# A change to a kernel

A Trainium2 kernel in raw Bass. Each change is traced through the code before it is run; then its result is given, and at the end why.

## The kernel

This version passes the check below. Parts that the changes do not touch are left out, as marked.

~~~python
import numpy as np
import concourse.bass as bass
from concourse import mybir
from contextlib import ExitStack, nullcontext
F32 = mybir.dt.float32
I32 = mybir.dt.int32
U32 = mybir.dt.uint32
ALU = mybir.AluOpType
ACT = mybir.ActivationFunctionType
AX = mybir.AxisListType
B, S, D, KX = 8, 112, 256, 375
H, HD = 16, 16
F, E = 1024, 8
C = D // 128
FC = F // 128
FEED = [((0, 1), 33.06), ((2, 3), 37.07), ((4, 5), 42.71), ((6,), 47.72), ((7,), 51.24)]
FN = max(len(batches) for batches, _ in FEED) * S
KP, KC = 125, 3
HG = 4
NG = H // HG
# ... lines 21 to 28 stand in the diff
RS, RP, RO = 4, 2, 2
EPS = 1e-5
FAR = 4096.0
RT = 4
PIECES = [FC * len(batches) * S // 448 for batches, _ in FEED]
FIRST_PIECE = [sum(PIECES[:q]) for q in range(len(FEED) + 1)]
SELF_AT = 384
COLS = dict(b1=0, b2=2, b3=4, cqb=6, ckb=8, cvb=10, sqb=12, skb=14, svb=16, fib=18, cog=26, cobe=28,
            sog=30, sobe=32, gamma=34, beta=50, moeb1=66, cent=130)
NCOLS = 146
# ... lines 39 to 44 left out
LAG = 8
# ... lines 46 to 147 left out
    last = max(at + SHIFT.get((stage, i), 0) for at, stage, i in due if stage == "rk")
    due += [(last + lag, stage, u) for stage, lags in HEAD.items() for u, lag in enumerate(lags)]
    due = [(at + SHIFT.get((stage, i), 0), stage, i) for at, stage, i in due]
    order, count = [], {}
    for _, stage, _ in sorted(due, key=lambda d: d[0]):
# ... lines 153 to 160 left out
    count, before = 0, {}
# ... lines 162 to 168 left out
PT, _ = number({"as": 1, "at": 1, "ct": 1, "st": 1, "pr": 1, "f1": 1})
COPIED, _ = number({"at": 1, "ct": 1, "st": 1, "pr": 1})
SCORED, _ = number({"qk": 1})
OPENED, N_NORM = number(dict(ay=1, cy=1, sy=1, f2=1, zf=1))
FINISHED, _ = number(dict(ab=1, cb=1, sb=1, zf=1, zb=1))
FINISHES = dict(ay="ab", cy="cb", sy="sb", f2="zf", zf="zb")
PROBS, _ = number({"as": 1, "cm": 1, "sm": HG})
NEGMAX, _ = number({"as": 1, "sm": 1})
RECIPS, _ = number({"cn": 1, "sn": 1})
# ... lines 178 to 184 stand in the diff
            return ctx.enter_context(nc.sbuf_tensor(name, shape, dt))
        def sem(name):
            return ctx.enter_context(nc.semaphore(name))
        MOE_WORDS = E * 2 * C * F
# ... lines 189 to 195 left out
        def ring(words, shape, n=2):
# ... lines 197 to 234 left out
        zero = arena[:, top[0] - 2 * XW:top[0]].rearrange("p (r w) -> p r w", r=2)
        fo_sb = take(FC * D).rearrange("p (f d) -> p f d", f=FC)
        spread = take(len(ROWS) * D).rearrange("p (r d) -> p r d", r=len(ROWS))
        R = {name: spread[0:S, i] for i, name in enumerate(ROWS)}
        row_bias = {"c": v_bias[:, 0], "s": v_bias[:, 1]}
        W = {name: (wA, wC, wS)[i // 4][:, i % 4] for i, name in enumerate(WEIGHTS)}
        moe_w = arena[:, 0:MOE_WORDS].rearrange("p (e w) -> p e w", e=E)
        words = MOE_WORDS // E
        assert first_end >= words and cross_end >= 5 * words and self_end >= MOE_WORDS and E * D <= C * F, (first_end, cross_end, self_end)
        late = [MOE_WORDS]
        def take_late(words):
            late[0] += words
            assert late[0] <= ARENA
            return arena[:, late[0] - words:late[0]]
        b2_sb = take_late(E * D).rearrange("p (e d) -> p e d", e=E)
# ... lines 250 to 256 stand in the diff
        done_T = x3T.rearrange("p c n -> p (c n)")
        xs_early = done_T[:, 0:XW]
        xsn_early = done_T[:, XW:XW + D]
        sel = [done_T[0:S, k:k + 128] for k in (XW + D, B * S + 2 * D)]
        xsn_late = done_T[0:S, B * S:B * S + 2 * D].rearrange("p (u d) -> p u d", u=LATE)
        slots = spread[0:S, 0, 0:128]
        assert XW + D + 128 <= (B - LATE) * S and 2 * D + 128 <= (B - LATE) * S
        xrows = sb("xrows", [128, B, XW])
        x1 = xrows[:, :, 0:D]
        consts = sb("consts", [128, NCOLS])
        ident = sb("ident", [128, 128])
# ... lines 268 to 281 left out
        token = sb("token", [128, B])
# ... lines 283 to 293 left out
        spare = sb("spare", [128, 2, B])
        past = sb("past", [128, B])
# ... lines 296 to 311 stand in the diff
        pt_bank = [ctx.enter_context(nc.psum_tensor(f"bank_pt{i}", [128, 512], F32)) for i in range(RP)]
        out_bank = [ctx.enter_context(nc.psum_tensor(f"bank_out{i}", [128, 512], F32)) for i in range(RO)]
        bank = [*score_bank, *pt_bank, *out_bank]
        def col(name, i=0, p=128):
            return consts[0:p, COLS[name] + i:COLS[name] + i + 1]
        w_first, w_second, w_third, w_cross, w_out, w_self, w_ffn = [sem(n) for n in "w_first w_second w_third w_cross w_out w_self w_ffn".split()]
        consts_in, b4_in, cob_in, rows_in, v_bias_in, x_first_in, x_second_in, x_early_in, x_late_in, xrow_first_in, xrow_in, zero_in, moe_b2_in = [sem(n) for n in (
            "consts_in", "b4_in", "cob_in", "rows_in", "v_bias_in", "x_first_in", "x_second_in", "x_early_in", "x_late_in", "xrow_first_in", "xrow_in", "zero_in", "moe_b2_in")]
        ctx_in, mask_in = (sem("ctx_in0"), sem("ctx_in1")), (sem("mask_in0"), sem("mask_in1"))
        setup, setup_dve, pool_setup, biases_added = sem("setup"), sem("setup_dve"), sem("pool_setup"), sem("biases_added")
        (out_full, out_free, score_full, pt_full, pt_free, scores_masked, negmax_ready, probs_ready, recips_ready, recips_spread,
         stats_ready, vareps_ready, rstd_ready, norm_done, resid_ready, x1_biased, hidden_ready,
         dve_chain, pool_chain) = [sem(n) for n in (
            "out_full out_free score_full pt_full pt_free scores_masked negmax_ready probs_ready recips_ready recips_spread "
# ... lines 326 to 341 stand in the diff
            stage = stage_of_pt[n]
            if stage[0] == "f1":
                return hidden_ready, HIDDEN[stage] + 1
            return (probs_ready, PROBS[stage] + 1) if stage[0] == "as" else (pt_free, COPIED[stage] + 1)
        def scores_read(n, b):
            return [(scores_masked, n * HG + b + 1)] * (n < GROUPS) + [(probs_ready, PROBS["sm", n - LAG] + b + 1) for _ in range(n >= LAG)]
        def pieces(i):
            q = next(q for q in range(len(FEED)) if i < FIRST_PIECE[q + 1])
            batches, per = FEED[q][0], FC // PIECES[q]
# ... lines 351 to 353 left out
        def halves(i):
            return [(kind, h, at) for kind, h, at in (("c", i, 0), ("s", i - LAG // 2, S)) if 0 <= h < C * B]
# ... lines 356 to 368 stand in the diff
            sp.dma_start(wA[:, 0:1], weights[:, 0:1]).then_inc(w_first, 16)
            sp.dma_start(wA[:, 1:2], weights[:, 1:2]).then_inc(w_second, 16)
            sp.dma_start(consts[:, :], cols).then_inc(consts_in, 16)
            sp.dma_start(xT_sb[:, 1:2], xT[:, 1:2]).then_inc(x_second_in, 16)
            sp.dma_start(wA[:, 2:4], weights[:, 2:4]).then_inc(w_third, 16)
            sp.dma_start(xT_sb[:, 2:4], xT[:, 2:4]).then_inc(x_early_in, 16)
            sp.dma_start(R["b4"], rows[:, 0:D].to_broadcast([S, D])).then_inc(b4_in, 16)
            sp.dma_start(resid[0:S, 0:4], xrow[:, 0:4]).then_inc(xrow_first_in, 16)
            for u in range(B):
                if u >= 2:
                    sp.wait_ge(out_full, 1 + max(OUT["ck", C * (u - 1) - 1], OUT["cv", KC * (u - 1) - 1]))
                sp.dma_start(context[:, u % 2], ctxT[u]).then_inc(ctx_in[u % 2], 16)
                if u >= 2:
                    sp.wait_ge(scores_masked, H * (u - 1))
                sp.dma_start(masks[0:S, u % 2], mask[u:u + 1].to_broadcast([S, KX])).then_inc(mask_in[u % 2], 16)
                if u == 0:
                    sp.dma_start(xT_sb[:, 4:8], xT[:, 4:8]).then_inc(x_late_in, 16)
                    sp.dma_start(resid[0:S, 4:8], xrow[:, 4:8]).then_inc(xrow_in, 16)
                if u == 1:
                    sp.wait_ge(out_free, OUT["ax", 0] + 1)
                    sp.dma_start(wC[:, 3:4], weights[:, 7:8]).then_inc(w_out, 16)
                    sp.dma_start(wS, weights[:, 8:12]).then_inc(w_self, 16)
                if u == 2:
                    sp.wait_ge(setup, SETUP)
                    for t in range(TILES):
                        dst = x_slots[t * 128:(t + 1) * 128, :] if t < E else x_more[(t - E) * 128:(t - E + 1) * 128, :]
                        sp.dma_start(dst, zero[:, t % 2]).then_inc(zero_in, 16)
                if u == 3:
                    sp.dma_start(fi_sb, fi).then_inc(w_ffn, 16)
                    sp.dma_start(fo_sb, fo).then_inc(w_ffn, 16)
                if u == B - 2:
                    sp.wait_ge(out_free, OUT["ax", B - 1] + 1)
                    sp.dma_start(moe_w[:, 0], moe[0]).then_inc(moe_in[0], 16)
            sp.wait_ge(out_free, OUT["cy", B - 1] + 1)
            for e in range(1, 5):
                sp.dma_start(moe_w[:, e], moe[e]).then_inc(moe_in[e], 16)
            sp.wait_ge(out_free, OUT["sy", B - 1] + 1)
            for e in range(5, E):
                sp.dma_start(moe_w[:, e], moe[e]).then_inc(moe_in[e], 16)
            sp.wait_ge(scattered, 16 * (B - LATE))
            sp.wait_ge(hidden_ready, EARLY_PIECES)
            sp.dma_start(xs_early, x_slots[0:128, :]).then_inc(early_in, 16)
            sp.wait_ge(hidden_ready, FIRST_PIECE[-1])
            sp.dma_start(b2_sb.rearrange("p e d -> p (e d)"), b2rows.to_broadcast([128, E * D])).then_inc(moe_b2_in, 16)
            sp.wait_ge(out_free, N_OUT)
# ... lines 414 to 427 stand in the diff
            def out_slot(n):
                if n >= RO:
# ... lines 430 to 459 left out
            for stage, i in STEPS:
# ... lines 461 to 508 left out
                elif stage in ("cy", "sy"):
                    src, w, h = (OTc, "co", C * i + 1) if kind == "c" else (OTs, "so", C * i + 1 + LAG // 2)
# ... lines 511 to 577 left out
                elif stage == "pv":
                    dst = out_slot(slot)
                    for kind, h, at in halves(i):
# ... lines 581 to 585 left out
                        for p in range(2):
                            for c in range(kc):
                                for j in range(HG):
                                    cols = ((m * HG + j) * 3 + p) * HD
# ... lines 590 to 633 left out
                elif stage == "se":
# ... lines 635 to 638 left out
                    if i == LATE - 1:
                        last.then_inc(t_xT_full, 1)
                for n in range(WARM.get((stage, i), 0)):
                    if n == 0:
                        pe.wait_ge(probs_ready, PROBS["sm", GROUPS - 1] + HG)
                    mm(bank[0][:, 0:128], ident[:, :], ident[:, :], start=True, stop=True)
# ... lines 645 to 675 stand in the diff
                        pe.wait_ge(t_normed, j + 1)
                        if j >= 2:
                            pe.wait_ge(t_xT_ready, j - 1)
                        for c in range(C):
                            last = nc.tensor.transpose(bank[4 + j % 2][:, c * 128:(c + 1) * 128],
                                                       xsn[:, j % 2, c * 128:(c + 1) * 128], ident[:, :])
                        last.then_inc(t_xT_full, 1)
                with when_used(pe, used, t):
                    if t == 1:
# ... lines 685 to 695 stand in the diff
            v = nc.vector
            chain = [0]
            def link(ins):
# ... lines 699 to 703 left out
            v.reduce_sum(qhead[:, :], ident[:, :].rearrange("p (h d) -> p h d", d=HD), axis=AX.X).then_inc(setup_dve, 1)
            dve.wait_ge(setup_dve, 1)
            v.reduce_sum(qmask[:, :], qhead[:, :].rearrange("p (r h) -> p h r", h=2), axis=AX.X).then_inc(setup_dve, 1)
# ... lines 707 to 741 left out
            for stage, i in STEPS:
                kind, slot = stage[0], OUT.get((stage, i))
                if stage == "aqk":
                    if i >= 2:
                        dve.wait_ge(pt_full, PT["as", i - 2] + 1)
                    src = full(slot)
                    for m in range(C):
                        last = v.tensor_scalar(QTa[:, i % 2, m], src[:, m * S:(m + 1) * S], col("b1", m), 1.0 / D ** 0.5, ALU.add, ALU.mult)
                    last.then_inc(out_free, 1)
                    add_bias(KTa[:, i % 2], full(slot + 1), "b2").then_inc(out_free, 1)
                elif stage in ("cq", "sqk"):
                    if i >= 2:
                        dve.wait_ge(score_full, SCORED["qk", NG * (i - 1) - 1 + (LAG if kind == "s" else 0)] + 1)
                    qz, bias = (qzC, "cqb") if kind == "c" else (qzS, "sqb")
                    src = full(slot)
# ... lines 757 to 783 left out
                elif stage == "pv":
                    src = full(slot)
# ... lines 786 to 796 left out
                elif stage in ("ay", "cy", "sy", "f2"):
                    k = open_norm(stage, i)
                    src = full(slot)
# ... lines 800 to 818 left out
                elif stage in ("ax", "zx"):
# ... lines 820 to 823 left out
                    src = full(slot)
                    dst = x1T[:, i % 4] if kind == "a" else x5T[:, i % 2]
                    v.tensor_copy(dst, src[:, 0:2 * S].rearrange("p (c s) -> p c s", c=C)).then_inc(out_free, 1)
                elif stage in ("cx", "sx"):
# ... lines 828 to 831 left out
                    src = full(slot)
# ... lines 833 to 886 left out
                elif stage == "sc":
                    src, k = full(slot), OPENED["zf", i]
# ... lines 889 to 912 left out
                elif stage == "rk":
                    src = full(slot)
# ... lines 915 to 927 left out
                elif stage == "en":
                    dve.wait_ge(early_in, 16)
                    v.tensor_scalar(xsn_early, xs_early[:, 0:D], xs_early[:, MEAN:MEAN + 1], xs_early[:, RSTD:RSTD + 1],
                                    ALU.subtract, ALU.mult).then_inc(early_normed, 1)
                elif stage == "xn":
# ... lines 933 to 935 left out
                    v.tensor_scalar(xsn_late[:, i], xrows[0:S, u, 0:D], xrows[0:S, u, MEAN:MEAN + 1], xrows[0:S, u, RSTD:RSTD + 1],
                                    ALU.subtract, ALU.mult).then_inc(late_normed, 1)
            dve.wait_ge(out_free, N_OUT)
            def place_rest():
                ec = [0]
                def elink(ins):
                    ec[0] += 1
# ... lines 943 to 949 stand in the diff
                elink(v.tensor_copy(ends[:, 0:1], nmore[:, 0:1]))
# ... lines 951 to 969 stand in the diff
                if j == 0:
                    v.tensor_copy(tile_token[:, 0:1], x[:, TOKEN:TOKEN + 1]).then_inc(t_normed, 1)
# ... lines 972 to 1003 stand in the diff
                linked()
                link(v.bn_stats(stats[:, j % NR], yrow[:, j % 2]))
                linked()
                v.bn_aggr(meanvar[:, j % NR], stats[:, j % NR]).then_inc(t_stats, 1)
            def finish_tile(j):
                dve.wait_ge(t_rstd, j + 1)
                if j >= 2:
                    dve.wait_ge(y_sent[j % 2], 16 * (j // 2))
                v.tensor_scalar(ys[:, j % 2], yrow[:, j % 2], meanvar[:, j % NR, 0:1], rstd[:, j % NR], ALU.subtract, ALU.mult)\
                    .then_inc(t_y_ready, 1)
            gain_tile(0)
            normalise_tile(0)
# ... lines 1016 to 1027 stand in the diff
        def _(act):
            a = nc.scalar
            act.wait_ge(w_first, 16)
            act.dma_start(wC[:, 0:3], weights[:, 4:7]).then_inc(w_cross, 16)
            act.dma_start(R["cob"], rows[:, D:2 * D].to_broadcast([S, D])).then_inc(cob_in, 16)
            act.dma_start(v_bias, vb.unsqueeze(0).to_broadcast([128, 2, D])).then_inc(v_bias_in, 16)
# ... lines 1034 to 1036 left out
            for stage, i in STEPS:
                kind = stage[0]
                if stage == "as":
# ... lines 1040 to 1042 left out
                    a.activation(probsA[0:S, i % 2], pt_bank[PT[stage, i] % RP][0:S, 0:S], ACT.Exp,
                                 bias=negmax["a"][0:S, i], accum_out=sums["a"][0:S, i]).then_inc(probs_ready, 1)
# ... lines 1045 to 1054 left out
                elif stage == "sm":
# ... lines 1056 to 1059 left out
                    for j in range(HG):
# ... lines 1061 to 1063 left out
                        a.activation(probsS[0:S, (i % 2) * HG + j], score_bank[j][0:S, SELF_AT:SELF_AT + S], ACT.Exp,
                                     bias=negmax["s"][0:S, u, at:at + 1], accum_out=sums["s"][0:S, u, at:at + 1])\
# ... lines 1066 to 1079 left out
                elif stage == "f1":
                    q, batches, n, chunks_of = pieces(i)
                    if i == 0:
                        act.wait_ge(zero_in, 16 * TILES)
# ... lines 1084 to 1086 left out
                    for at, f in enumerate(chunks_of):
                        last = a.activation(hiddenT[:, q % 2, f, 0:n], pt_bank[PT[stage, i] % RP][:, at * n:(at + 1) * n], ACT.Gelu, bias=col("fib", f))
                    last.then_inc(hidden_ready, 1)
# ... lines 1090 to 1109 stand in the diff
            g = nc.gpsimd
            g.memset(ident[:, :], 0.0).then_inc(pool_setup, 1)
            pool.wait_ge(pool_setup, 1)
            g.affine_select(out=ident[:, :], in_=ident[:, :], compare_op=ALU.not_equal, fill=1.0, base=0, pattern=[[-1, 128]],
                            channel_multiplier=1).then_inc(setup, 1)
# ... lines 1115 to 1119 left out
            g.memset(zero, 0.0).then_inc(setup, 1)
            g.memset(scal[:, 2:3], EPS / 4).then_inc(setup, 1)
            g.memset(lower[:, :], 1.0).then_inc(pool_setup, 1)
            g.memset(ones[:, :], 1.0).then_inc(setup, 1)
            pool.wait_ge(pool_setup, 2)
            g.affine_select(out=lower[:, :], in_=lower[:, :], compare_op=ALU.is_gt, fill=0.0, base=0, pattern=[[1, S]],
# ... lines 1126 to 1136 stand in the diff
                   allow_small_or_imprecise_dtypes=True).then_inc(setup, 1)
            pool.wait_ge(setup, 16)
            g.tensor_copy(xrows[:, :, TOKEN], token[:, :]).then_inc(setup, 1)
            g.iota(zero[:, :, TOKEN], pattern=[[128, 2]], base=B * S, channel_multiplier=1,
                   allow_small_or_imprecise_dtypes=True).then_inc(setup, 1)
            vareps_count = [0]
            def inverse_deviation(k, rows, stats_sem, ready_sem, n, eps=0):
                pool.wait_ge(stats_sem, n + 1)
                g.tensor_tensor(vareps[0:rows, k % NR], meanvar[0:rows, k % NR, 1:2], scal[0:rows, eps:eps + 1], ALU.add).then_inc(vareps_ready, 1)
                vareps_count[0] += 1
                pool.wait_ge(vareps_ready, vareps_count[0])
                g.tensor_tensor(rstd[0:rows, k % NR], vareps[0:rows, k % NR], scal[0:rows, 1:2], ALU.pow).then_inc(ready_sem, 1)
            chain = 0
            for stage, i in STEPS:
# ... lines 1151 to 1197 left out
                elif stage in ("cb", "sb"):
# ... lines 1199 to 1206 left out
                    g.tensor_tensor(resid[0:S, i], ybuf[0:S, k % NR], R[gain], ALU.mult).then_inc(pool_chain, 1)
                    chain += 1
                    pool.wait_ge(pool_chain, chain)
                    g.tensor_tensor(resid[0:S, i], resid[0:S, i], R[shift], ALU.add).then_inc(resid_ready, 1)
            def send(j):
                pool.wait_ge(t_y_ready, j + 1)
                if j >= 2:
# ... lines 1214 to 1220 stand in the diff
                for b in range(2 * t, min(2 * t + 2, B)):
# ... lines 1222 to 1239 stand in the diff
    a = {n: np.ascontiguousarray(v) for n, v in inputs.items()}
    at, xa, mo = "L0_attn_", "L0_xattn_", "L0_ffn_"
# ... lines 1242 to 1248 left out
    cols = [a[at + n] for n in ("b1", "b2", "b3")]
# ... lines 1250 to 1252 left out
    rows = [a[at + "b4"]] + [a[xa + n] for n in ("co_b", "co_g", "co_be", "so_b", "so_g", "so_be", "fo_b", "fo_g", "fo_be")]
    moe1 = a[mo + "W1"].transpose(0, 2, 1).reshape(E, C, 128, F).transpose(0, 2, 1, 3).reshape(E, 128, C * F)
    moe2 = a[mo + "W2"].transpose(0, 2, 1).reshape(E, FC, 128, D).transpose(0, 2, 1, 3).reshape(E, 128, FC * D)
    arrays = {
        "xT": x.reshape(B, S, C, 128).transpose(3, 0, 2, 1),
        "xrow": x.transpose(1, 0, 2),
        "ctxT": a["ctx_1024"].reshape(B, KX, C, 128).transpose(0, 3, 2, 1),
        "mask": a["mask_Bx1x1xS2_ff0"].reshape(B, KX),
        "weights": np.stack([chunks(m) for m in w], axis=1),
        "fi": chunks(a[xa + "fi_w"]),
        "fo": chunks(a[xa + "fo_w"]),
        "cols": np.concatenate([columns(c) for c in cols] + [cent], axis=1),
# ... lines 1265 to 1277 stand in the diff
    return r.results[0]["out"][0:B * S].reshape(B, S, D)
~~~

## The check

Each version is built for the chip and then run in the instruction-level simulator with its race detector on. The run must end, and the outputs must be finite and agree with the reference within bounds. A version can fail by a data race, a semaphore race, a deadlock, NaN or inf, wrong values, a read of memory that it has not written, or a refusal by the build. The simulator fills memory that was never written with NaN and refuses most reads of bytes that still belong to an earlier tile.

## Change 1, to the kernel above

~~~diff
--- before.py
+++ after.py
@@ -21,8 +21,14 @@
 GROUPS = B * NG
 HB = 128 // HD
 VW = 3 * D // 2
-EXTRA = (B * S - 1) // 128
-TILES = E + EXTRA
+SUB = 32
+SUBS = 128 // SUB
+PARTS = (B * S - 128) // SUB
+MIXED = PARTS // SUBS
+TILES = E + MIXED
+MIXED_AT = 7
+EXPERT_AT = [t if t < MIXED_AT else t - 1 for t in range(E + 1)]
+PW = 3 * D + F
 XW = D + 4
 ALPHA, TOKEN, MEAN, RSTD = range(D, XW)
 NR = 6
@@ -178,7 +184,7 @@
 RESID, _ = number({"as": 1, "ab": 1, "cb": 1, "sb": 1})
 HIDDEN, _ = number({"f1": 1})
 KEPT, _ = number({"cq": 1})
-def decoder_layer(nc, xT, xrow, ctxT, mask, weights, fi, fo, cols, rows, vb, b2rows, moe, x_slots, x_more, out):
+def decoder_layer(nc, xT, xrow, ctxT, mask, weights, fi, fo, cols, rows, vb, b2rows, expert_rows, moe, x_slots, x_more, out):
     ctx = ExitStack()
     with ctx:
         def sb(name, shape, dt=F32):
@@ -250,7 +256,12 @@
         xs = take_late(4 * XW).rearrange("p (r d) -> p r d", r=4)
         xsn = take_late(2 * D).rearrange("p (r d) -> p r d", r=2)
         xsT = take_late(2 * C * 128).rearrange("p (r c s) -> p r c s", r=2, c=C)
-        w1_moved = take_late(2 * C * F).rearrange("p (r c f) -> p r c f", r=2, c=C)
+        params = take_late(3 * PW).rearrange("p (r w) -> p r w", r=3)
+        hid_rows = take_late(F)
+        part_ge = take_late(PARTS * (E - 1)).rearrange("p (k e) -> p k e", k=PARTS)
+        part_expert = take_late(PARTS)
+        over = take_late(E * PARTS).rearrange("p (e k) -> p e k", e=E)
+        slot_ge = take_late(MIXED * (E - 1)).rearrange("p (m e) -> p m e", m=MIXED)
         hidT = take_late(2 * F).rearrange("p (r f s) -> p r f s", r=2, f=FC)
         yrow = take_late(2 * D).rearrange("p (r d) -> p r d", r=2)
         ys = take_late(2 * D).rearrange("p (r d) -> p r d", r=2)
@@ -296,16 +307,17 @@
         slotf = sb("slotf", [128, B])
         token_slot = sb("token_slot", [128, B], U32)
         token_slot2 = sb("token_slot2", [128, B], U32)
-        thr = sb("thr", [128, E, EXTRA])
-        over = sb("over", [128, E, EXTRA])
+        thr = sb("thr", [128, PARTS])
         nmore = sb("nmore", [128, E])
         ends = sb("ends", [128, E])
         base = sb("base", [128, E])
         rt = sb("rt", [128, B, E])
-        tidx = sb("tidx", [128, EXTRA, E - 1])
-        tge = sb("tge", [128, EXTRA, E - 1])
-        tilef = sb("tilef", [128, EXTRA])
-        tile_expert = sb("tile_expert", [128, EXTRA + 1], I32)
+        slot_at = sb("slot_at", [128, MIXED])
+        from_slot = sb("from_slot", [128, E])
+        expertf = sb("expertf", [128, MIXED])
+        part_row = sb("part_row", [128, PARTS], U32)
+        parts_total = sb("parts_total", [128, 1], I32)
+        slot_expert = sb("slot_expert", [128, MIXED], U32)
         tile_token = sb("tile_token", [128, TILES], U32)
         scores = ctx.enter_context(nc.psum_tensor("bank_scores", [128, RS * 512], F32))
         score_bank = [scores[:, b * 512:(b + 1) * 512] for b in range(RS)]
@@ -326,16 +338,18 @@
             "stats_ready vareps_ready rstd_ready norm_done resid_ready x1_biased hidden_ready "
             "dve_chain pool_chain").split()]
         (e_chain, x5_stats, x5_vareps, x5_rstd, best_ready, best_scaled, exped, alphaed, picked, placed, scattered, totals, more_placed,
-         more_scattered, moe_in0, t_normed, t_xT_full, t_xT_ready, t_w1_moved, t_hid_full, t_hid_ready,
+         more_scattered, moe_in0, t_normed, t_xT_full, t_xT_ready, t_gained, t_rows_full, t_rows_ready, t_hid_full, t_hid_ready,
          t_y_full, t_y_added, t_stats, t_rstd, t_y_ready,
          early_in, early_normed, late_normed, selected) = [sem(n) for n in (
             "e_chain x5_stats x5_vareps x5_rstd best_ready best_scaled exped alphaed picked placed scattered totals more_placed "
-            "more_scattered moe_in0 t_normed t_xT_full t_xT_ready t_w1_moved t_hid_full t_hid_ready "
+            "more_scattered moe_in0 t_normed t_xT_full t_xT_ready t_gained t_rows_full t_rows_ready t_hid_full t_hid_ready "
             "t_y_full t_y_added t_stats t_rstd t_y_ready "
             "early_in early_normed late_normed selected").split()]
         moe_in = [moe_in0] + [sem(f"moe_in{e}") for e in range(1, E)]
         y_sent = (sem("y_sent0"), sem("y_sent1"))
         tile_in = [sem(f"tile_in{i}") for i in range(4)]
+        params_in = [sem(f"params_in{i}") for i in range(3)]
+        part_in = [sem(f"part_in{k}") for k in range(SUBS)]
         block = ctx.enter_context(nc.Block())
         stage_of_pt = {PT[stage]: stage for stage in PT}
         def pt_read(n):
@@ -356,13 +370,13 @@
         def group(n):
             u, g = divmod(n, NG)
             return u, g, g // 2, g % 2
-        def further_tiles(engine, experts=True):
+        def mixed(t):
+            return 0 if t == MIXED_AT else t - E if t > E else None
+        def parts_used(engine):
             engine.wait_ge(more_placed, 3)
-            loaded = [engine.value_load(tile_expert[0:1, c:c + 1], min_val=0, max_val=E - 1)
-                      for c in (*range(EXTRA if experts else 0), EXTRA)]
-            return loaded[-1], loaded[:-1]
-        def when_used(engine, used, j):
-            return engine.If(used > j - E) if j >= E else nullcontext()
+            return engine.value_load(parts_total[0:1, 0:1], min_val=0, max_val=PARTS)
+        def when_used(engine, used, t):
+            return engine.If(used > SUBS * (t - E)) if t > E else nullcontext()
         @block.sync
         def _(sp):
             sp.dma_start(xT_sb[:, 0:1], xT[:, 0:1]).then_inc(x_first_in, 16)
@@ -414,14 +428,18 @@
             sp.wait_ge(scattered, 16 * B)
             used = None
             for t in range(TILES):
-                if t == E:
-                    used, _ = further_tiles(sp, experts=False)
+                if t == MIXED_AT:
                     sp.wait_ge(more_scattered, 16 * B)
+                if t == E + 1:
+                    used = parts_used(sp)
                 with when_used(sp, used, t):
                     if t >= 4:
                         sp.wait_ge(t_stats, t - 3)
-                    src = x_slots[t * 128:(t + 1) * 128, :] if t < E else x_more[(t - E) * 128:(t - E + 1) * 128, :]
+                    m = mixed(t)
+                    src = x_slots[EXPERT_AT[t] * 128:(EXPERT_AT[t] + 1) * 128, :] if m is None else x_more[m * 128:(m + 1) * 128, :]
                     sp.dma_start(xs[:, t % 4], src).then_inc(tile_in[t % 4], 16)
+            for t in (E - 1, E):
+                sp.wait_ge(y_sent[t % 2], 16 * (t // 2 + 1))
         @block.tensor
         def _(pe):
             mm = nc.tensor.matmul
@@ -645,31 +663,44 @@
             pe.wait_ge(out_free, N_OUT)
             pe.wait_ge(placed, B)
             mm(bank[7][:, 0:E], ones[0:S, :], chosen[0:S, B - 1], start=True, stop=True).then_inc(totals, 1)
-            expert, used = list(range(E)), None
+            used = None
             for t in range(TILES):
-                if t == 3:
-                    pe.wait_ge(more_placed, 3)
-                    used = pe.value_load(tile_expert[0:1, EXTRA:EXTRA + 1], min_val=0, max_val=E - 1)
-                if t > 3:
-                    expert += [pe.value_load(tile_expert[0:1, c:c + 1], min_val=0, max_val=E - 1)
-                               for c in range(2 * (t - 4), 2 * (t - 3)) if c < EXTRA]
+                m, halves_of = mixed(t), [bank[2 * (t % 2) + half] for half in range(2)]
+                if t == 5:
+                    used = parts_used(pe)
+                def hidden_of_rows(half):
+                    pe.wait_ge(t_rows_ready, 2 * m + half + 1)
+                    for f in range(4):
+                        last = nc.tensor.transpose(halves_of[half][:, f * 128:(f + 1) * 128],
+                                                   hid_rows[:, (4 * half + f) * 128:(4 * half + f + 1) * 128], ident[:, :])
+                    last.then_inc(t_hid_full, 1)
                 with when_used(pe, used, t):
-                    if t < E:
-                        pe.wait_ge(moe_in[t], 16)
+                    if m is None:
+                        pe.wait_ge(moe_in[EXPERT_AT[t]], 16)
+                    else:
+                        for k in range(SUBS):
+                            pe.wait_ge(part_in[k], 16 * (m + 1))
                     pe.wait_ge(t_xT_ready, t + 1)
                     if t >= 2:
                         pe.wait_ge(t_hid_ready, 2 * (t - 1))
-                    if t < E:
-                        w1 = moe_w[:, t, 0:C * F].rearrange("p (c f) -> p c f", c=C)
+                    if m is None:
+                        w1 = moe_w[:, EXPERT_AT[t], 0:C * F].rearrange("p (c f) -> p c f", c=C)
+                        for f in range(FC):
+                            for c in range(C):
+                                last = mm(halves_of[f // 4][:, f % 4 * 128:(f % 4 + 1) * 128],
+                                          w1[:, c, f * 128:(f + 1) * 128], xsT[:, t % 2, c], start=c == 0, stop=c == C - 1)
+                            if f % 4 == 3:
+                                last.then_inc(t_hid_full, 1)
                     else:
-                        pe.wait_ge(t_w1_moved, t - E + 1)
-                        w1 = w1_moved[:, t % 2]
-                    for f in range(FC):
-                        for c in range(C):
-                            last = mm(bank[2 * (t % 2) + f // 4][:, f % 4 * 128:(f % 4 + 1) * 128],
-                                      w1[:, c, f * 128:(f + 1) * 128], xsT[:, t % 2, c], start=c == 0, stop=c == C - 1)
-                        if f % 4 == 3:
-                            last.then_inc(t_hid_full, 1)
+                        w1 = moe_w[:, 0:SUBS, 0:C * F].rearrange("p k (c f) -> p k c f", c=C)
+                        for half in range(2):
+                            for c in range(C):
+                                for k in range(SUBS):
+                                    at = slice(SUB * k, SUB * k + SUB)
+                                    last = mm(halves_of[half][at, :], xsT[:, t % 2, c, at], w1[:, k, c, half * F // 2:(half + 1) * F // 2],
+                                              start=c == 0, stop=c == C - 1)
+                            last.then_inc(t_rows_full, 1)
+                        hidden_of_rows(0)
                 j = t + 1
                 if j < TILES:
                     with when_used(pe, used, j):
@@ -685,11 +716,21 @@
                         pe.wait_ge(more_placed, 1)
                     if t >= 2:
                         pe.wait_ge(t_y_added, t - 1)
-                    w2 = moe_w[:, bass.ds(expert[t], 1), C * F:].rearrange("p e (f d) -> p (e f) d", f=FC)
-                    for f in range(FC):
-                        if f % 4 == 0:
-                            pe.wait_ge(t_hid_ready, 2 * t + f // 4 + 1)
-                        last = mm(bank[6 + t % 2][:, 0:D], hidT[:, t % 2, f], w2[:, f], start=f == 0, stop=f == FC - 1)
+                    if m is None:
+                        w2 = moe_w[:, EXPERT_AT[t], C * F:].rearrange("p (f d) -> p f d", f=FC)
+                        for f in range(FC):
+                            if f % 4 == 0:
+                                pe.wait_ge(t_hid_ready, 2 * t + f // 4 + 1)
+                            last = mm(bank[6 + t % 2][:, 0:D], hidT[:, t % 2, f], w2[:, f], start=f == 0, stop=f == FC - 1)
+                    else:
+                        hidden_of_rows(1)
+                        w2 = moe_w[:, 0:SUBS, C * F:].rearrange("p k (f d) -> p k f d", f=FC)
+                        for f in range(FC):
+                            if f % 4 == 0:
+                                pe.wait_ge(t_hid_ready, 2 * t + f // 4 + 1)
+                            for k in range(SUBS):
+                                at = slice(SUB * k, SUB * k + SUB)
+                                last = mm(bank[6 + t % 2][at, 0:D], hidT[:, t % 2, f, at], w2[:, k, f], start=f == 0, stop=f == FC - 1)
                     last.then_inc(t_y_full, 1)
         @block.vector
         def _(dve):
@@ -943,7 +984,8 @@
                     ins.then_inc(e_chain, 1)
                     dve.wait_ge(e_chain, ec[0])
                 dve.wait_ge(totals, 1)
-                v.tensor_tensor(over[:, :, :], bank[7][:, 0:E].unsqueeze(2).to_broadcast([128, E, EXTRA]), thr[:, :, :], ALU.is_gt)\
+                v.tensor_tensor(over[:, :, :], bank[7][:, 0:E].unsqueeze(2).to_broadcast([128, E, PARTS]),
+                                thr[:, :].unsqueeze(1).to_broadcast([128, E, PARTS]), ALU.is_gt)\
                     .then_inc(more_placed, 1)
                 dve.wait_ge(more_placed, 1)
                 elink(v.reduce_sum(nmore[:, :], over[:, :, :], axis=AX.X))
@@ -951,19 +993,23 @@
                 for e in range(1, E):
                     elink(v.tensor_tensor(ends[:, e:e + 1], ends[:, e - 1:e], nmore[:, e:e + 1], ALU.add))
                 elink(v.tensor_tensor(base[:, :], ends[:, :], nmore[:, :], ALU.subtract))
-                elink(v.tensor_scalar(base[:, :], base[:, :], 128.0, -128.0, ALU.mult, ALU.add))
+                elink(v.tensor_scalar(base[:, :], base[:, :], float(SUB), -128.0, ALU.mult, ALU.add))
                 elink(v.tensor_tensor(rt[0:S], onehot[0:S], base[0:S].unsqueeze(1).to_broadcast([S, B, E]), ALU.mult))
                 elink(v.reduce_sum(slotf[0:S], rt[0:S], axis=AX.X))
                 elink(v.tensor_tensor(slotf[0:S], slotf[0:S], rank[0:S], ALU.add))
                 elink(v.tensor_scalar(past[0:S], rank[0:S], 127.5, FAR, ALU.is_lt, ALU.mult))
                 elink(v.tensor_tensor(slotf[0:S], slotf[0:S], past[0:S], ALU.max))
                 v.tensor_tensor(token_slot2[0:S], slotf[0:S], spare[0:S, 1], ALU.min).then_inc(more_placed, 1)
-                elink(v.tensor_tensor(tge[:, :, :], tidx[:, :, :], ends[:, 0:E - 1].unsqueeze(1).to_broadcast([128, EXTRA, E - 1]),
-                                      ALU.is_ge))
-                elink(v.reduce_sum(tilef[:, :], tge[:, :, :], axis=AX.X))
-                v.tensor_copy(tile_expert[:, EXTRA:], ends[:, E - 1:])
-                v.tensor_copy(tile_expert[:, 0:EXTRA], tilef[:, :]).then_inc(more_placed, 1)
-            expert = list(range(E))
+                elink(v.tensor_scalar(from_slot[:, :], ends[:, :], float(SUB), 128.0, ALU.mult, ALU.add))
+                elink(v.tensor_tensor(part_ge, thr[:, :].unsqueeze(2).to_broadcast([128, PARTS, E - 1]),
+                                      from_slot[:, 0:E - 1].unsqueeze(1).to_broadcast([128, PARTS, E - 1]), ALU.is_ge))
+                elink(v.reduce_sum(part_expert, part_ge, axis=AX.X))
+                elink(v.tensor_scalar(part_row[:, :], part_expert, 128.0, token[:, 0:1], ALU.mult, ALU.add))
+                elink(v.tensor_tensor(slot_ge, slot_at[:, :].unsqueeze(2).to_broadcast([128, MIXED, E - 1]),
+                                      from_slot[:, 0:E - 1].unsqueeze(1).to_broadcast([128, MIXED, E - 1]), ALU.is_ge))
+                elink(v.reduce_sum(expertf[:, :], slot_ge, axis=AX.X))
+                v.tensor_copy(slot_expert[:, :], expertf[:, :])
+                v.tensor_copy(parts_total[:, :], ends[:, E - 1:]).then_inc(more_placed, 1)
             def normalise_tile(j):
                 dve.wait_ge(tile_in[j % 4], 16 * (j // 4 + 1))
                 x = xs[:, j % 4]
@@ -972,32 +1018,48 @@
                     return
                 if j >= 2:
                     dve.wait_ge(t_xT_full, j - 1)
-                v.tensor_scalar(xsn[:, j % 2], x[:, 0:D], x[:, MEAN:MEAN + 1], x[:, RSTD:RSTD + 1], ALU.subtract, ALU.mult)\
-                    .then_inc(t_normed, 1)
+                m = mixed(j)
+                if m is None:
+                    v.tensor_scalar(xsn[:, j % 2], x[:, 0:D], x[:, MEAN:MEAN + 1], x[:, RSTD:RSTD + 1], ALU.subtract, ALU.mult)\
+                        .then_inc(t_normed, 1)
+                else:
+                    dve.wait_ge(params_in[m % 3], 16 * (m // 3 + 1))
+                    v.scalar_tensor_tensor(xsn[:, j % 2], x[:, 0:D], x[:, MEAN:MEAN + 1], params[:, m % 3, 0:D],
+                                           ALU.subtract, ALU.mult).then_inc(t_gained, 1)
+                    dve.wait_ge(t_gained, m + 1)
+                    v.scalar_tensor_tensor(xsn[:, j % 2], xsn[:, j % 2], x[:, RSTD:RSTD + 1], params[:, m % 3, D:2 * D],
+                                           ALU.mult, ALU.add).then_inc(t_normed, 1)
                 v.tensor_copy(tile_token[:, j:j + 1], x[:, TOKEN:TOKEN + 1])
             def gain_tile(j):
                 dve.wait_ge(t_xT_full, j + 1)
                 if j >= 2:
                     dve.wait_ge(t_hid_full, 2 * (j - 1))
+                if mixed(j) is not None:
+                    v.tensor_copy(xsT[:, j % 2].rearrange("p c s -> p (c s)"), bank[4 + j % 2][:, 0:D]).then_inc(t_xT_ready, 1)
+                    return
                 for c in range(C):
-                    g = consts[:, bass.ds(expert[j] * C + COLS["gamma"] + c, 1)]
-                    b = consts[:, bass.ds(expert[j] * C + COLS["beta"] + c, 1)]
                     src = bank[4 + j % 2][:, c * 128:(c + 1) * 128] if j else bank[2 + c][:, 0:128]
-                    last = v.tensor_scalar(xsT[:, j % 2, c], src, g, b, ALU.mult, ALU.add)
+                    last = v.tensor_scalar(xsT[:, j % 2, c], src, col("gamma", EXPERT_AT[j] * C + c), col("beta", EXPERT_AT[j] * C + c),
+                                           ALU.mult, ALU.add)
                 last.then_inc(t_xT_ready, 1)
-                if j >= E:
-                    if j == E:
-                        dve.wait_ge(moe_in[E - 1], 16)
-                    v.tensor_copy(w1_moved[:, j % 2].rearrange("p c f -> p (c f)"),
-                                  moe_w[:, bass.ds(expert[j], 1), 0:C * F].rearrange("p e w -> p (e w)")).then_inc(t_w1_moved, 1)
+            def rows_tile(j):
+                m = mixed(j)
+                if m:
+                    dve.wait_ge(t_hid_full, 2 * (j if m > 1 else MIXED_AT + 1))
+                for half in range(2):
+                    dve.wait_ge(t_rows_full, 2 * m + half + 1)
+                    at = slice(half * F // 2, (half + 1) * F // 2)
+                    v.tensor_tensor(hid_rows[:, at], bank[2 * (j % 2) + half][:, :], params[:, m % 3, 3 * D:][:, at], ALU.add)\
+                        .then_inc(t_rows_ready, 1)
             def add_tile(j):
                 if j == 0:
                     dve.wait_ge(moe_b2_in, 16)
                 if j >= 2:
                     dve.wait_ge(t_y_ready, j - 1)
                 dve.wait_ge(t_y_full, j + 1)
-                v.tensor_tensor(yrow[:, j % 2], bank[6 + j % 2][:, 0:D],
-                                b2_sb[:, bass.ds(expert[j], 1)].rearrange("p e d -> p (e d)"), ALU.add).then_inc(t_y_added, 1)
+                m = mixed(j)
+                v.tensor_tensor(yrow[:, j % 2], bank[6 + j % 2][:, 0:D], b2_sb[:, EXPERT_AT[j]] if m is None else params[:, m % 3, 2 * D:3 * D],
+                                ALU.add).then_inc(t_y_added, 1)
                 dve.wait_ge(t_y_added, j + 1)
                 link(v.scalar_tensor_tensor(yrow[:, j % 2], yrow[:, j % 2], xs[:, j % 4, ALPHA:ALPHA + 1], xs[:, j % 4, 0:D],
                                             ALU.mult, ALU.add))
@@ -1016,12 +1078,12 @@
             normalise_tile(1)
             used = None
             for t in range(TILES + 1):
-                for j, step in ((t + 1, gain_tile), (t + 2, normalise_tile), (t - 1, finish_tile), (t, add_tile)):
+                for j, step in ((t, rows_tile), (t + 1, gain_tile), (t + 2, normalise_tile), (t - 1, finish_tile), (t, add_tile)):
                     if t == 0 and step == add_tile:
                         place_rest()
-                        used, more = further_tiles(dve)
-                        expert += more
-                    if 0 <= j < TILES:
+                    if t == 5 and step == add_tile:
+                        used = parts_used(dve)
+                    if 0 <= j < TILES and not (step == rows_tile and mixed(j) is None):
                         with when_used(dve, used, j):
                             step(j)
         @block.scalar
@@ -1090,20 +1152,22 @@
                 elif stage == "al":
                     act.wait_ge(best_scaled, i + 1)
                     a.activation(ex[0:S, i:i + 1], best[0:S, i:i + 1], ACT.Tanh).then_inc(exped, 1)
-            expert, used = list(range(E)), None
+            used = None
             for j in range(TILES):
-                if j == E:
-                    used, more = further_tiles(act)
-                    expert += more
+                if j == E + 1:
+                    used = parts_used(act)
                 with when_used(act, used, j):
                     if j >= 2:
                         act.wait_ge(t_y_full, j - 1)
                     for half in range(2):
                         act.wait_ge(t_hid_full, 2 * j + half + 1)
-                        for f in range(4):
-                            b = consts[:, bass.ds(expert[j] * FC + COLS["moeb1"] + half * 4 + f, 1)]
-                            last = a.activation(hidT[:, j % 2, half * 4 + f], bank[2 * (j % 2) + half][:, f * 128:(f + 1) * 128],
-                                                ACT.Relu, bias=b)
+                        src = bank[2 * (j % 2) + half]
+                        if mixed(j) is None:
+                            for f in range(4):
+                                last = a.activation(hidT[:, j % 2, half * 4 + f], src[:, f * 128:(f + 1) * 128],
+                                                    ACT.Relu, bias=col("moeb1", EXPERT_AT[j] * FC + half * 4 + f))
+                        else:
+                            last = a.activation(hidT[:, j % 2, half * 4:half * 4 + 4].rearrange("p f s -> p (f s)"), src[:, :], ACT.Relu)
                         last.then_inc(t_hid_ready, 1)
         @block.gpsimd
         def _(pool):
@@ -1126,11 +1190,11 @@
                             channel_multiplier=-1).then_inc(setup, 1)
             g.iota(rev[:, :], pattern=[[-1, E]], base=E, channel_multiplier=0,
                    allow_small_or_imprecise_dtypes=True).then_inc(setup, 1)
-            g.iota(thr[:, :, :], pattern=[[0, E], [128, EXTRA]], base=128, channel_multiplier=0,
+            g.iota(thr[:, :], pattern=[[SUB, PARTS]], base=128, channel_multiplier=0,
                    allow_small_or_imprecise_dtypes=True).then_inc(setup, 1)
-            g.iota(tidx[:, :, :], pattern=[[1, EXTRA], [0, E - 1]], base=0, channel_multiplier=0,
+            g.iota(slot_at[:, :], pattern=[[128, MIXED]], base=128, channel_multiplier=1,
                    allow_small_or_imprecise_dtypes=True).then_inc(setup, 1)
-            for c, tiles in enumerate((E, EXTRA)):
+            for c, tiles in enumerate((E, MIXED)):
                 g.iota(spare[:, c], pattern=[[128, B]], base=tiles * 128, channel_multiplier=1,
                        allow_small_or_imprecise_dtypes=True).then_inc(setup, 1)
             g.iota(token[:, :], pattern=[[S, B]], base=0, channel_multiplier=1,
@@ -1214,7 +1278,19 @@
                     pool.wait_ge(y_sent[j % 2], 16 * (j // 2))
                 g.indirect_dma_start(out=out, out_offset=bass.IndirectOffsetOnAxis(ap=tile_token[:, j:j + 1], axis=0),
                                      in_=ys[:, j % 2], in_offset=None, bounds_check=B * S + 255).then_inc(y_sent[j % 2], 16)
-            for t in range(E):
+            def gather_params(m):
+                if m >= 3:
+                    pool.wait_ge(t_y_added, 1 + (MIXED_AT if m == 3 else E + m - 3))
+                g.indirect_dma_start(out=params[:, m % 3], out_offset=None, in_=expert_rows,
+                                     in_offset=bass.IndirectOffsetOnAxis(ap=slot_expert[:, m:m + 1], axis=0),
+                                     bounds_check=E - 1).then_inc(params_in[m % 3], 16)
+            def gather_part(m, k):
+                pool.wait_ge(t_y_full, k + 1 if m == 0 else 1 + (MIXED_AT if m == 1 else E + m - 1))
+                g.indirect_dma_start(out=moe_w[:, k], out_offset=None, in_=moe.rearrange("e p w -> (e p) w"),
+                                     in_offset=bass.IndirectOffsetOnAxis(ap=part_row[:, SUBS * m + k:SUBS * m + k + 1], axis=0),
+                                     bounds_check=E * 128 - 1).then_inc(part_in[k], 16)
+            used = None
+            for t in range(E + 1):
                 if t:
                     send(t - 1)
                 inverse_deviation(t, 128, t_stats, t_rstd, t, eps=2)
@@ -1222,18 +1298,36 @@
                     if b == 0:
                         pool.wait_ge(more_placed, 2)
                     g.indirect_dma_start(out=x_more, out_offset=bass.IndirectOffsetOnAxis(ap=token_slot2[0:S, b:b + 1], axis=0),
-                                         in_=xrows[0:S, b], in_offset=None, bounds_check=(EXTRA + B) * 128 - 1).then_inc(more_scattered, 16)
+                                         in_=xrows[0:S, b], in_offset=None, bounds_check=(MIXED + B) * 128 - 1).then_inc(more_scattered, 16)
+                if t == 0:
+                    pool.wait_ge(more_placed, 3)
+                if t < SUBS:
+                    gather_part(0, t)
+                if t == SUBS:
+                    gather_params(0)
                 if t == 4:
-                    used, _ = further_tiles(pool, experts=False)
-            send(E - 1)
+                    used = parts_used(pool)
+                if t >= 6:
+                    with pool.If(used > SUBS * (t - 5)):
+                        gather_params(t - 5)
+                if t == E:
+                    with pool.If(used > SUBS):
+                        for k in range(SUBS):
+                            gather_part(1, k)
+            send(E)
             with ExitStack() as further:
-                for t in range(E, TILES):
-                    further.enter_context(pool.If(used > t - E))
+                for t in range(E + 1, TILES):
+                    further.enter_context(pool.If(used > SUBS * (t - E)))
                     inverse_deviation(t, 128, t_stats, t_rstd, t, eps=2)
+                    if t - 5 < MIXED:
+                        with pool.If(used > SUBS * (t - 5)):
+                            gather_params(t - 5)
+                    if t + 1 < TILES:
+                        with pool.If(used > SUBS * (t + 1 - E)):
+                            for k in range(SUBS):
+                                gather_part(t + 1 - E, k)
                     send(t)
                     further.callback(pool.wait_ge, y_sent[t % 2], 16 * (t // 2 + 1))
-            for j in (E - 2, E - 1):
-                pool.wait_ge(y_sent[j % 2], 16 * (j // 2 + 1))
 def kernel(**inputs):
     import concourse.bacc as bacc
     from concourse.bass_utils import run_bass_kernel_spmd
@@ -1265,13 +1359,14 @@
         "rows": np.concatenate(rows).reshape(1, -1),
         "vb": np.stack([a[xa + "cv_b"], a[xa + "sv_b"]]),
         "b2rows": a[mo + "b2"].reshape(1, E * D),
+        "expert_rows": np.concatenate([a[mo + n] for n in ("gamma", "beta", "b2", "b1")], axis=1),
         "moe": np.concatenate([moe1, moe2], axis=2),
     }
     arrays = {n: np.ascontiguousarray(v) for n, v in arrays.items()}
     nc = bacc.Bacc("TRN2", target_bir_lowering=False, num_devices=1)
     ap = {n: nc.dram_tensor(n, v.shape, mybir.dt.from_np(v.dtype), kind="ExternalInput").ap() for n, v in arrays.items()}
     x_slots = nc.dram_tensor("x_slots", ((E + B) * 128, XW), F32, kind="Internal").ap()
-    x_more = nc.dram_tensor("x_more", ((EXTRA + B) * 128, XW), F32, kind="Internal").ap()
+    x_more = nc.dram_tensor("x_more", ((MIXED + B) * 128, XW), F32, kind="Internal").ap()
     out = nc.dram_tensor("out", (B * S + 256, D), F32, kind="ExternalOutput").ap()
     decoder_layer(nc, **ap, x_slots=x_slots, x_more=x_more, out=out)
     r = run_bass_kernel_spmd(nc, [arrays], core_ids=[0])
~~~

### Trace

1. Hunks in order.
- Constants: SUB=32, SUBS=4, PARTS=(896-128)/32=24, MIXED=6, TILES=14, EXPERT_AT=[0,1,2,3,4,5,6,6,7], PW=1792.
- Arena: `w1_moved` goes. `params`, `hid_rows`, `part_ge`, `part_expert`, `over` and `slot_ge` come.
- Small SBUF tensors: `thr`, `slot_at`, `from_slot`, `expertf`, `part_row`, `slot_expert`, `parts_total`.
- Semaphores: `t_gained`, `t_rows_full`, `t_rows_ready`, `params_in[3]`, `part_in[4]`.
- SP: tile 7 reads `x_more`, tile 8 reads expert 7, and the final `y_sent` waits move here.
- PE: mixed tiles use 32-column tiles in banks 0-3 and 6-7, plus transposes.
- DVE: `place_rest`, the mixed normalise, `rows_tile`.
- ACT: Relu without bias on mixed tiles.
- Pool: gathers into `params` and `moe_w[:, 0:4]`, a loop of nine tiles, nested Ifs.
- Host: `expert_rows`, and `x_more` sized by MIXED.

2. Space. Late words added: 5376+1024+168+24+192+42=6826, less 4096, a net 2730 words or 10,920 bytes per partition inside the arena. `assert late[0] <= ARENA` guards it; ARENA's line is left out, so the total cannot be formed. Nothing printed decides against it.

3. Slot arithmetic. `thr[k]`=128+32k, so `nmore` is ceil((n-128)/32) for an expert above 128. One expert with 896 tokens gives 24 parts; 129 and 767 give 1+20. The limit of 24 holds. `base` is 32*(ends-nmore)-128, and rank 128 lands on its part's first slot. `part_ge` reduces to k >= ends[e]; summing seven gives the expert, at most 7. `part_row` is then expert*128+p, because `token[p,0]`=p, at most 1023 against `E * 128 - 1`. `slot_at`=128+128m+p does the same per slot. Each step that a later one of them reads is an `elink`, except `over`, after which VectorE waits for `more_placed` 1. `slot_expert` precedes the `parts_total` copy that raises `more_placed` to 3, on the in-order VectorE queue. Correct.

4. Could `over` overwrite arena bytes still in use? `place_rest` runs after `normalise_tile(1)` and `normalise_tile(2)`, whose loads follow `sp.wait_ge(scattered, 16 * B)`. Earlier-stage readers have fed those scatters. Closed as far as printed.

5. PE on mixed tile 7 (m=0). Outputs are `halves_of[half][at, :]` at partitions 0, 32, 64 and 96, K=128, M=32, N=512. Does `start` for k=1 erase k=0's partial sum in the same bank? The Trainium skill's PSUM page puts `first_mm`'s clearing at bank × the 32-partition quadrants written, so each k owns a quadrant. The second product in bank 7 does likewise. Column starts 0/32/64/96 are legal on the TensorE page. Banks 2 and 3 wait for `t_hid_ready` 12, tile 5's Relu. Closed.

6. Row handoff. `rows_tile(7)` waits `t_rows_full` 1 and 2, adds b1 and raises `t_rows_ready`. PE transposes half 0 after 1, transposes tile 8's input, then half 1 after 2. For j=9 (m=1), `hid_rows` is reused after `t_hid_full` 16, tiles 0 to 7; for j=10 after 20, tiles 0 to 9. A cycle? DVE iteration 7 does rows(7), then gain(8), which needs tile 8's transposes; PE reaches those after half 0. No cycle.

7. Parameters. `expert_rows` holds gamma, beta, b2, b1 at 0, 256, 512, 768, matching the slices read. `gather_params(0)` is issued at Pool t=4, after `t_stats` 5; normalise(7) is in DVE iteration 5. m=1 is issued at Pool t=6 and needed in iteration 7. m=3 reuses slot 0 after `t_y_added` 8, tile 7's last read; m=5 waits 11, tile 10. Closed.

8. Weights. `gather_part(0, k)` waits `t_y_full` k+1, after tile k's last matmul; experts 4 to 7 stay. m=1 waits 8, tile 7; m=2 waits 10, tile 9. PE waits `part_in[k]` at 16, 32, 48. Pool at t=8 needs add(8), which does not need tile 9's product. No cycle or overwrite. At the last, m=5 gathers after `t_y_full` 13, tile 12.

9. Operands and branches. `rows_tile` and `add_tile` take one PSUM input each. The second `scalar_tensor_tensor` waits `t_gained` m+1. Tiles 9 to 13 run under used > 4*(t-8) on every engine, and `used` is loaded before t=9 everywhere. SP's last waits, `y_sent[1]` 64 and `y_sent[0]` 80, count tiles 7 and 8. Closed.

10. Scatters to `out`. `send(j)` uses `tile_token[:, j:j + 1]`. Empty slots keep the token number of the zero fill, `base=B * S` with `pattern=[[128, 2]]`: 896+p for half 0, 1024+p for half 1. The unchanged fill picks `zero[:, t % 2]` by storage index: x_slots e has half e%2 and x_more m has half m%2. Formerly processing tile t had half t%2, so two neighbouring sends used disjoint spare rows, and same-half sends were ordered by `y_sent[j % 2]`. Does the new order keep that?
- Tile 6: expert 6, half 0.
- Tile 7: x_more 0, filled at t=8, half 0.
- Tile 8: x_slots 7, half 1.
- Tile 9: x_more 1, half 1.
The pairs 6/7 and 8/9 now share spare rows.

11. Is send(6) ordered before send(7)? send(7) waits `t_y_ready` 8 and `y_sent[1]` 48, which is tile 5. DVE's finish waits are cut from the view only by parity: finish(7) waits `y_sent[1]`, and finish(6) waited `y_sent[0]` 48, tile 4. Tile 6's completion, `y_sent[0]` 64, is first awaited by finish(8), after finish(7). The gather between, `gather_params(2)` inside an If, has no wait of its own. Sharing the Pool queue does not help: the DMA page says two DMAs through one engine are not ordered, and only the completion semaphore orders them. For 8/9, send(9) waits `y_sent[1]` 64, not tile 8's `y_sent[0]` 80. Inside Pool's Ifs nothing awaits 80 before send(9); DVE awaits it at finish(10).

12. Do the rows really meet? Tile 6 has empty p from expert 6's count upward when it holds under 128; the mean is 112. Tile 7 has empty p in part tails or unused parts. A common p in both writes `out[896+p]` twice. It needs the input's counts, which are not printed, but is likely. Those rows are cut off by `[0:B * S]`, so values are unharmed.

13. Weighing. The arithmetic, handoffs and gathers hold. The one fault is the unordered double write of spare rows by neighbouring sends, dependent on counts and on the detector following indirect rows. The two spare halves point to that hazard. Forecast: a data race on `out`, with a pass as the alternative.

Verdict before the run: it fails with a data race (chance of passing: 43 in 100).

### Result

The version failed with a data race.

~~~text
RaceCondition: Single-core race (core 0)
WRITE(out) without proper synchronization with prior op WRITE(out) that updates y_sent0 to 64, but this WRITE only waited on y_sent0 >= 48. Both are SDMA packets (numbered per (queue, engine) ring, over the whole run, in the order their producers registered them): prior is packet #27 on SWDGE queue 0 (qPoolDynamic) engine 12; current is packet #28 on SWDGE queue 0 (qPoolDynamic) engine 12: same ring (engine 12), but no packet from #27 up to (not including) #28 carries DMB or WB, and a bit on the later packet itself orders nothing before it. Remedy: DMB or WB on the earlier packet (or one betwe [cut]
Prior Instruction I-7747 :  PL DMACopy out=[dt.float32@out_set:[[256, 1152], [1, 256]]] in=[dt.float32@arena_set+46266:[[48834, 128], [1, 256]], dt.uint32@tile_token_set+6:[[14, 128], [1, 1]], R[Pool_val_1151_7745]] queue=qPoolDynamic mode=Copy oob_is_err=True cce_op=AluOpType.bypass single_packet=False ant_dge_precooked=False  update:S[y_sent0]+=16
Current Instruction I-7763 :  PL DMACopy out=[dt.float32@out_set:[[256, 1152], [1, 256]]] in=[dt.float32@arena_set+46522:[[48834, 128], [1, 256]], dt.uint32@tile_token_set+7:[[14, 128], [1, 1]], R[Pool_val_1151_7761]] queue=qPoolDynamic mode=Copy oob_is_err=True cce_op=AluOpType.bypass single_packet=False ant_dge_precooked=False  update:S[y_sent1]+=16
~~~

## Trying a fix

Steps 10 and 11 found it: the prior write reads `tile_token` column 6, the current one column 7. Tile 6 raises `y_sent0` to 64, while send(7) is covered only to 48. The swapped processing order needs swapped fill halves, which also separates tiles 8 and 9.

~~~diff
--- before.py
+++ after.py
@@ -407,5 +407,6 @@
                     for t in range(TILES):
                         dst = x_slots[t * 128:(t + 1) * 128, :] if t < E else x_more[(t - E) * 128:(t - E + 1) * 128, :]
-                        sp.dma_start(dst, zero[:, t % 2]).then_inc(zero_in, 16)
+                        half = (t + 1) % 2 if t in (MIXED_AT, E) else t % 2
+                        sp.dma_start(dst, zero[:, half]).then_inc(zero_in, 16)
                 if u == 3:
                     sp.dma_start(fi_sb, fi).then_inc(w_ffn, 16)
~~~

Expert 7's slots, sent as tile 8, take half 0, and `x_more` 0, sent as tile 7, takes half 1. Every tile t then owns half t % 2: neighbours write disjoint spare rows, and same-half sends stay ordered by `y_sent[j % 2]`. No wait, count or space changes, so no deadlock is added. The risk is a second fault in the mixed tiles that this race hid. Chance of passing: 77 in 100.

The patched version passed the check.

The pass confirms that giving storage indices 7 and 8 each other's halves removes the reported race; the patched version was not run on a chip. It cures the fault: neighbouring tiles write disjoint spare rows, with no wait added and nothing of the change given up. The same line mends tiles 8 and 9, whose clash no run reported separately. The feared second fault did not appear in this run.

## Why change 1 failed

The rule is that two DMA writes must go to different bytes, or the second must be issued only after the first is known to be complete. The Trainium skill's DMA page agrees that one queue does not order two writes. Before the change, fill and processing order agreed: neighbouring sends had different halves, and each same-half send waited on its own `y_sent`. On a chip the returned data would be unharmed: the clash lies in rows from 896 up, which `["out"][0:B * S]` drops.

The trace in hindsight. Steps 10 and 11 decided it, and the patched version bears out the shared half, which the message does not print. Step 12's "likely" is settled: an empty position common to tiles 6 and 7 did occur. The second pair, tiles 8 and 9, shares a half in the printed code, and no wait for `y_sent[0]` 80 stands between its sends, but the message does not reach it; it can clash only where tile 9 runs and the two tiles have an empty position in common. The patched version gives them halves 0 and 1. Step 4 rested on left-out lines, and step 2 could not form the arena total; the run got past the build.

To carry over. When a change reorders DMA writes or moves their destinations, find every two writes that may share bytes, the dummy rows of padding included, and check that the first is known to be complete before the second is issued. Here that means recomputing each tile's dummy half in the new order and comparing it with the semaphore that orders sends of that half.
